# A change to a kernel

A Trainium2 kernel in Tile. Each change is traced through the code before it is run; then its result is given, and at the end why.

## The inputs

From the reference program:

~~~python
kernel_name = 'mk_conv_seq_d2_conv_nchw512_da11cf'
def setup_inputs(seed: int = 0):
    np.random.seed(seed)
    _w = jnp.asarray
    def _rec_inputs():
        import jax
        import jax.numpy as jnp
        _gk = jax.random.key(seed)
        x = -0.0002928 + 1 * jax.random.normal(jax.random.fold_in(_gk, 1), (8, 512, 32, 32), jnp.float32)
        return x
    x = _rec_inputs()
    def _L0_conv_setup():
        import jax, jax.numpy as jnp
        import numpy as np
        import math
        C = 512
        NUM_HEADS = 8
        HEAD_DIM = C // NUM_HEADS
        GROUPS = 8
        EPS = 1e-05
        key = jax.random.key(seed)
        ks = jax.random.split(key, 7)
        B, H, W = (8, 32, 32)
        x = jax.random.normal(ks[0], (B, C, H, W), dtype=jnp.float32)
        gn_scale = jax.random.normal(ks[1], (C,), dtype=jnp.float32) * 0.02 + 1.0
        gn_bias = jax.random.normal(ks[2], (C,), dtype=jnp.float32) * 0.02
        qkv_w = jax.random.normal(ks[3], (3 * C, C), dtype=jnp.float32) / math.sqrt(C)
        qkv_b = jax.random.normal(ks[4], (3 * C,), dtype=jnp.float32) * 0.02
        proj_w = jax.random.normal(ks[5], (C, C), dtype=jnp.float32) / math.sqrt(C)
        proj_b = jax.random.normal(ks[6], (C,), dtype=jnp.float32) * 0.02
        return {'x': x, 'gn_scale': gn_scale, 'gn_bias': gn_bias, 'qkv_w': qkv_w, 'qkv_b': qkv_b, 'proj_w': proj_w, 'proj_b': proj_b}
    _L0_conv_all = _L0_conv_setup()
    _L0_conv_in = {k: v for k, v in _L0_conv_all.items() if k in ('gn_scale', 'gn_bias', 'qkv_w', 'qkv_b', 'proj_w', 'proj_b', )}
    del _L0_conv_all
    def _L1_conv_setup():
        import jax, jax.numpy as jnp
        import numpy as np
        NUM_HEADS = 8
        NUM_GROUPS = 32
        EPS = 1e-05
        key = jax.random.key(seed)
        ks = jax.random.split(key, 7)
        B, C, H, W = (8, 512, 32, 32)
        x = jax.random.normal(ks[0], (B, C, H, W), dtype=jnp.float32)
        gn_w = jnp.ones((C,), dtype=jnp.float32)
        gn_b = jnp.zeros((C,), dtype=jnp.float32)
        qkv_w = jax.random.normal(ks[1], (3 * C, C), dtype=jnp.float32) * (1.0 / np.sqrt(C))
        qkv_b = jnp.zeros((3 * C,), dtype=jnp.float32)
        proj_w = jax.random.normal(ks[2], (C, C), dtype=jnp.float32) * (1.0 / np.sqrt(C))
        proj_b = jnp.zeros((C,), dtype=jnp.float32)
        return {'x': x, 'gn_w': gn_w, 'gn_b': gn_b, 'qkv_w': qkv_w, 'qkv_b': qkv_b, 'proj_w': proj_w, 'proj_b': proj_b}
    _L1_conv_all = _L1_conv_setup()
    _L1_conv_in = {k: v for k, v in _L1_conv_all.items() if k in ('gn_w', 'gn_b', 'qkv_w', 'qkv_b', 'proj_w', 'proj_b', )}
    del _L1_conv_all
    return {
        "x": x,
        "L0_conv_gn_scale": _L0_conv_in["gn_scale"],
        "L0_conv_gn_bias": _L0_conv_in["gn_bias"],
        "L0_conv_qkv_w": _L0_conv_in["qkv_w"],
        "L0_conv_qkv_b": _L0_conv_in["qkv_b"],
        "L0_conv_proj_w": _L0_conv_in["proj_w"],
        "L0_conv_proj_b": _L0_conv_in["proj_b"],
        "L1_conv_gn_w": _L1_conv_in["gn_w"],
        "L1_conv_gn_b": _L1_conv_in["gn_b"],
        "L1_conv_qkv_w": _L1_conv_in["qkv_w"],
        "L1_conv_qkv_b": _L1_conv_in["qkv_b"],
        "L1_conv_proj_w": _L1_conv_in["proj_w"],
        "L1_conv_proj_b": _L1_conv_in["proj_b"],
    }
~~~

## The kernel

This version passes the check below. Parts that the changes do not touch are left out, as marked.

~~~python
import math
from collections import deque
from contextlib import ExitStack
from functools import partial
import concourse.bass as bass
import concourse.tile as tile
from concourse import mybir
from concourse.bass import ts
from concourse.masks import make_identity
F32 = mybir.dt.float32
I32 = mybir.dt.int32
AF = mybir.ActivationFunctionType
# ... lines 13 to 15 left out
P = 128
# ... lines 17 to 19 left out
GAMMA, BETA, QB, KB, VB, PB = range(6)
# ... lines 21 to 23 left out
def fast_path(ctx, tc, x, qkv_wT, proj_wT, vecs, groups, out, flag):
    nc = tc.nc
    B, C, N = x.shape
    CC = C // P
    D = C // HEADS
    NT = N // P
    FD = 512
    NH = N // FD
    H = P // 2
    FD2 = FD // 2
    BL = 32
    SCALE = 1.0 / math.sqrt(D)
    ORDER = (1, 6, 2, 7, 5, 4, 3)
    PART = {1: 0, 7: P, 2: 2 * P, 4: 3 * P, 5: 4 * P, 6: 5 * P, 3: 6 * P}
    RAW = {1: (0, 0), 7: (0, FD2), 4: (2, FD2), 2: (2, 0)}
# ... lines 39 to 45 left out
    vpool = pool("vpool", 1)
    qkpool = pool("qkpool", 1)
    ppool = pool("ppool", 5)
# ... lines 49 to 56 left out
    mids = pool("mids", 1, space=bass.MemoryType.DRAM)
    sbank = [ps.tile([P, 2, FD], F32, tag=f"s{i}", name=f"s{i}") for i in range(2)]
    apair = [ps.tile([P, 2, FD], F32, tag=f"a{i}", name=f"a{i}") for i in range(2)]
    abank = [apair[i // 2][:, i % 2, :] for i in range(4)]
    turns = [t[:, i, :] for i in range(2) for t in (*sbank, *apair)]
# ... lines 62 to 65 left out
    half = const.tile([P, CC], F32, name="half")
    okay = const.tile([P, 2 * BL], F32, name="okay")
    asum = const.tile([P, 2 * B * CC], F32, name="asum")
    slots = [wpool.tile([P, 7, 7 * P], F32, tag=f"w{i}", name=f"w{i}") for i in range(2)]
    xn = xpool.tile([P, CC, N], F32, tag="xn", name="xn")
# ... lines 71 to 79 stand in the diff
    ]
    mid = [mids.tile([C, N], F32, tag=f"mid{b}", name=f"mid{b}") for b in range(B)]
    units = [(l, b) for l in range(2) for b in range(B)]
    def raw(inst):
        return getattr(inst, "ins", inst)
    def gate(*insts):
        n = raw(nc.tensor.nop(nofuse=True))
        for i in insts:
            tc.add_manual_dep(n, name_of(i), DEP, reason="tiles of the PE run independently")
    def follows(inst, other, reason):
        tc.add_manual_dep(raw(inst), name_of(other), DEP, reason=reason)
    seen = {t: deque(maxlen=48) for t in ("s0", "s1", "a0", "a1")}
    def on(engine, inst, tile_name, *banks):
        for other, its_engine, its_banks in seen[tile_name]:
            if its_engine != engine and not set(banks) & set(its_banks):
                tc.declare_no_dep(raw(inst), raw(other), reason="another bank of the pair")
        seen[tile_name].append((inst, engine, banks))
        return inst
# ... lines 98 to 105 left out
    class Left:
        def __init__(self, block, made):
            self.block, self.made = block, made
        def outer(self, k):
            return self.block[:, k - 1, :].rearrange("p (c o) -> p c o", c=2)
        def quarters(self, k):
            return {
                j: (self.block if at < FD else self.made)[:, k - 1, at % FD : at % FD + P]
                for j, at in PART.items()
            }
    left_slots = [Left(t[:, :, :FD], t[:, :, FD:]) for t in slots]
# ... lines 117 to 120 left out
    def load_raw(l, sel, left, ks=tuple(RAW), after=None):
# ... lines 122 to 129 left out
    def mix_left(left, engine=None):
        engine = engine or nc.vector
        add, sub = engine.tensor_add, engine.tensor_sub
        f = {k: left.block[:, k - 1, :] for k in range(1, 8)}
        a11, a21, a12, a22 = (left.block[:, :, i : i + P] for i in range(0, FD, P))
        s1, s2, s4 = (left.made[:, :, i : i + P] for i in range(0, 3 * P, P))
        return [
            partial(add, f[5], f[7], f[4]), partial(sub, f[6], f[5], f[1]),
            partial(sub, f[7], f[1], f[7]), partial(sub, f[3], f[2], f[6]),
        ], [
            partial(add, s1, a21, a22), partial(sub, s2, s1, a11),
            partial(sub, a21, a11, a21), partial(sub, s4, a12, s2),
        ]
# ... lines 143 to 153 stand in the diff
            low, high = whole[:, :2, :], whole[:, 2:, :]
            self.outer = {
                1: low[:, :, :FD], 7: low[:, :, FD:], 2: high[:, :, :FD], 3: high[:, :, FD:],
                5: made[:, 0], 6: made[:, 1], 4: made[:, 2],
            }
            self.views = {
                1: low.rearrange("p c (h q n) -> p h c q n", h=2, q=2),
                2: high.rearrange("p c (h q n) -> p h c q n", h=2, q=2),
                5: made[:, 0:2].rearrange("p f c (q n) -> p f c q n", q=2),
# ... lines 163 to 165 left out
        def mix(self, i):
            f = self.outer
            nc.vector.tensor_sub(
                *((f[5], f[7], f[1]), (f[6], f[3], f[5]), (f[4], f[2], f[6]), (f[7], f[3], f[7]))[i]
            )
        def quarter(self, pair, rooms, engine):
            v = self.views[pair[0]]
            t1, t2, t4 = rooms
            b11, b12, b21, b22 = (v[:, :, c, q, :] for c in range(2) for q in range(2))
            for i, k in enumerate(pair):
                self.inner[k] = {
                    1: b11[:, i], 2: b21[:, i], 3: b22[:, i], 7: b12[:, i],
                    5: t1[:, i], 6: t2[:, i], 4: t4[:, i],
                }
            sub = engine.tensor_sub
# ... lines 181 to 186 stand in the diff
    def singles(t):
        return [t[:, i // 2 : i // 2 + 1, i % 2 * FD2 : (i % 2 + 1) * FD2] for i in range(3)]
    def norm_parts(u, lo=0, hi=CC):
        l, _ = units[u]
        st = {}
        n = hi - lo
        def work(name):
            return small.tile([P, CC], F32, tag=name, name=f"{name}_{u}_{lo}")[:, :n]
# ... lines 195 to 211 left out
        def means(bank, *after):
            grouped(bank, st["mv"][:, :, 0], st["last"], *after)
            d = work("d")
            nc.vector.tensor_sub(d, st["mv"][:, :, 0], bank[:, :n])
            d2 = work("d2")
            nc.vector.tensor_mul(d2, d, d)
            e = st["e"] = work("e")
            st["last"] = nc.vector.tensor_add(e, d2, st["mv"][:, :, 1])
            st["mean"] = work("mean")
            st["read"] = nc.vector.tensor_copy(st["mean"], bank[:, :n])
        def variances(bank, *after):
            grouped(bank, st["e"], st["last"], *after)
            var = st["var"] = work("var")
            st["read"] = nc.vector.tensor_scalar_add(var, bank[:, :n], EPS)
            y = st["y"] = work("y")
            nc.gpsimd.tensor_tensor(y, var, half[:, :n], ALU.pow)
# ... lines 228 to 241 left out
        def apply(c, h):
            cols = xn[:, c, ts(h, FD)]
            nc.scalar.activation(
                cols, cols, AF.Identity,
                bias=st["shift"][:, c - lo : c - lo + 1], scale=st["scale"][:, c - lo : c - lo + 1],
# ... lines 247 to 254 left out
    def norm_first(weights, right):
        bank = sbank[1][:, 0, :]
# ... lines 257 to 283 left out
        def more():
# ... lines 285 to 298 left out
    def block_steps(bank, a, b, tokens, start, stop):
        steps = []
        for i in range(4 if tokens else 2):
            if tokens:
                dst = bank[:, i // 2, (i % 2) * FD2 : (i % 2 + 1) * FD2]
            else:
                dst = bank[:, i, :]
            for c in range(2):
                at, moving = (b, a) if tokens else (a, b)
                steps.append(
                    partial(
                        nc.tensor.matmul, dst, at[:, c, ts(i, P)], moving[:, c, :],
                        start=start and c == 0 and not (tokens and i % 2),
                        stop=stop and c == 1, skip_group_check=True,
                    )
                )
        return steps
    def run(steps):
        for step in steps:
            step()
    class Stream:
        def __init__(self, first):
            self.n, self.tail = first, None
        def close(self, fill=None):
# ... lines 323 to 340 stand in the diff
                on("ACT", n, s, 0)
            part(1, one, s, 0, True)
            seed(q11, 0)
            self.close()
            part(6, one, s, 0)
            seed(q21, 1)
            part(2, q11, m, 0)
            part(7, seventh, s, 1, not keep)
            late = latepool.tile([P, FD2], F32, tag="late", name=f"late_{self.n}")
            on("ACT", nc.scalar.copy(late, seventh), s, 1)
            part(5, one, s, 0)
            seed(q12, 0)
            def tail():
                part(4, q21, m, 1)
                seed(q22, 1)
                part(3, q12, m, 0)
                finish(main, m, late)
            self.tail = tail
    def in_two(cols):
        return cols.rearrange("p (a b) -> p a b", a=2)
    def twice(late):
        return late[:, None, :].to_broadcast([P, 2, FD2])
# ... lines 363 to 372 stand in the diff
                nc.vector.scalar_tensor_tensor(
                    in_two(t[:, 1, :]), in_two(main[:, 1, :]), vec[:, l, bias, 1:2], twice(late),
                    ALU.add, ALU.add,
                ),
                m, 1,
            )
        def u2(main, m, late):
            t = st["u2"] = accpool.tile([P, 2, FD], F32, tag="acc", name=f"u2_{name}")
            on("DVE", nc.vector.tensor_add(t, main, st["p1"]), m, 0, 1)
# ... lines 382 to 388 stand in the diff
                        t[:, i, :], main[:, i, :], step_vec[:, l, bias, i : i + 1], st["u2"][:, i, :],
                        ALU.add, ALU.add,
                    ),
                    m, i,
                )
            add_late(t, late)
        def w(main, m, i):
            t = st["u2"][:, i, :]
            on("DVE", nc.vector.tensor_add(t, main[:, i, :], t), m, i)
        return st, p1, u2, u3, w
    def make_pairs(stream, w, sel, bias, left, early, hook):
        l, _ = units[w.u]
        tiles = getattr(w, sel + "p")
        st, p1, u2, u3, wide = sum_steps(l, bias, f"{sel}_{w.u}", early)
        ready = w.ready
        def first_use(r, h):
            return 4 * NT * r + (NT * h if sel == "q" else NT // 2 * h)
        def result(r, h, more):
            def finish(main, m, late):
                to = tiles[r][:, :, ts(h, FD)]
                made = ready.setdefault(first_use(r, h), [])
                made.append(on("DVE", nc.vector.tensor_add(to, main, st[more]), m, 0, 1))
                made.append(add_late(to, late))
            return finish
        def fifth(main, m, late):
            to = tiles[1][:, :, FD:]
            made = ready.setdefault(first_use(1, 1), [])
            for i in range(2):
                wide(main, m, i)
                made.append(
                    on("DVE", nc.vector.tensor_add(to[:, i, :], main[:, i, :], st["u3"][:, i, :]), m, i)
                )
            made.append(add_late(to, late))
        steps = {
            1: p1, 6: u2, 2: result(0, 0, "p1"), 7: u3, 5: fifth, 4: result(1, 0, "u3"),
            3: result(0, 1, "u2"),
        }
        for k in ORDER:
            if k == 1 and early is not None:
                continue
            def finish(main, m, late, k=k):
# ... lines 430 to 435 stand in the diff
        st, p1, u2, u3, wide = sum_steps(l, PB, f"o_{w.u}")
        add = nc.vector.tensor_add
        res = w.res = {}
        def load(r, h):
            room, tag = {(1, 0): (rbpool, "rb"), (0, 1): (tmppool, "tmp")}.get((r, h), (ppool, "p"))
            t = res[r, h] = room.tile([P, 2, FD], F32, tag=tag, name=f"res{r}{h}_{w.u}")
            nc.sync.dma_start(t, block_rows(src, r, h))
        w.load_res = load
        def take(r, h, main, m, late):
            on("DVE", add(res[r, h], main, res[r, h]), m, 0, 1)
            add_late(res[r, h], late)
        def more(r, h, name):
# ... lines 448 to 462 left out
        def fifth(main, m, late):
            for i in range(2):
                for t in (res[0, 1], res[1, 1]):
                    on("DVE", add(t[:, i, :], main[:, i, :], t[:, i, :]), m, i)
            add_late(res[1, 1], late)
            more(1, 1, "u3")
            store(1, 1)
# ... lines 470 to 474 left out
            store(0, 1)
        steps = {1: first, 6: sixth, 2: second, 7: seventh, 5: fifth, 4: fourth, 3: third}
        def product(k):
            def finish(main, m, late):
                steps[k](main, m, late)
# ... lines 480 to 490 stand in the diff
            return t.rearrange("p a (b o) -> p (a b) o", b=2)
        def result(r, h, bank, more):
            to, cols = w.v[:, ts(h, NT // 2), ts(r, FD2)], of_tokens(bank)
            w.last["v"].append(
                nc.scalar.copy(to, cols) if more is None
                else nc.vector.tensor_add(to, cols, of_tokens(more))
            )
# ... lines 498 to 509 stand in the diff
        run(product(by, 6, True, False))
        u2 = acc("u2")
        nc.vector.tensor_add(u2, by, p1)
        hook("v", 6)
        run(product(bx, 2, False, True))
        result(0, 0, bx, None)
        hook("v", 2)
        run(product(by, 7, False, True))
        u3 = ppool.tile([P, 2, FD], F32, tag="p", name=f"u3_v_{u}")
# ... lines 519 to 526 left out
        steps = product(bz, 3, False, True)
# ... lines 528 to 533 left out
    def project_last(w, wproj, rest):
        l, b = units[w.u]
        dst = mid[b] if l == 0 else out[b]
# ... lines 537 to 545 left out
        for part in rest:
            part()
        for g in range(CC * NH):
            o, h = divmod(g, NH)
            products(g, CC - 1)
            cols = xn[:, o, ts(h, FD)]
            nc.vector.scalar_tensor_tensor(
                cols, turns[g], vec[:, l, PB, o : o + 1], cols, ALU.add, ALU.add
            )
# ... lines 555 to 578 stand in the diff
                for e in range(2):
                    nc.tensor.matmul(
                        bank[e * H : (e + 1) * H, j, :],
                        w.k[pr][j * H : (j + 1) * H, t * P + e * H : t * P + (e + 1) * H],
                        w.q[pr][j * H : (j + 1) * H, ts(qh, FD)],
# ... lines 584 to 586 left out
            p = ppool.tile([P, 2, FD], F32, tag="p", name=f"p_{u}_{s}")
            exp = nc.scalar.activation(p, bank, AF.Exp, scale=SCALE)
            state["exp"].append(exp)
            state["p"].append(p)
            return p
        def products(s):
# ... lines 593 to 604 stand in the diff
                for j in range(2):
                    lo = pr * P + j * D
                    nc.tensor.matmul(
                        banks[r][j * H : (j + 1) * H, :],
                        w.v[rows, t, lo : lo + D],
                        p[rows, j, :],
                        start=(t == 0),
                        stop=(t == NT - 1),
                    )
        def summed(s, p):
            c, t = divmod(s, NT)
            if t == 0:
                state["first"] = p
                return
            acc = state["acc"].get(c)
            if t == 1:
                acc = accpool.tile([P, 2, FD], F32, tag="acc", name=f"acc_{u}_{c}")
                state["acc"][c] = acc
                nc.vector.tensor_add(acc, state["first"], p)
            else:
# ... lines 625 to 633 stand in the diff
            tr = trpool.tile([P, 2, FD], F32, tag="tr", name=f"tr_{u}_{c}")
            nc.vector.transpose(tr, state["acc"].pop(c))
            state["tr"] = tr
        def reduced(c):
            pr, qh = divmod(c, NH)
            if qh == 0:
                state["red"] = small.tile([P, 2, NH, FD // BL], F32, tag="red", name=f"red_{u}_{pr}")
            red = state["red"]
# ... lines 642 to 676 left out
        def divide(pr):
# ... lines 678 to 682 left out
        def add_bias(pr, h):
            cols = ao[:, pr, ts(h, FD)]
            nc.scalar.activation(
                cols, cols, AF.Identity, bias=vec[:, units[u][0], VB, pr : pr + 1]
            )
# ... lines 688 to 692 left out
        for s in range(n_steps):
# ... lines 694 to 702 left out
            if c % NH == 0 and t == 5 and c > 1:
                reciprocals(c // NH - 1)
            if c % NH == 1 and t == 5 and c > 1:
                divide(c // NH - 1)
            if c % NH == 0 and t in (2, 3) and c > 2:
                add_bias(c // NH - 2, t - 2)
            summed(s, p)
# ... lines 710 to 722 stand in the diff
    nc.vector.memset(half, -0.5)
    nc.vector.memset(okay, 1.0)
    load_xn(0, 0, 2)
    nc.scalar.dma_start(gmat[:, 0, :], groups[0])
    load_xn(0, 2)
    nc.scalar.dma_start(gmat[:, 1, :], groups[1])
    nc.sync.dma_start(vec, vecs.rearrange("p (l v c) -> p l v c", l=2, v=6))
    slot_v, slot_q = left_slots
    first = {sel: mix_left(left) for sel, left in (("v", slot_v), ("q", slot_q), ("k", left_first_k))}
# ... lines 732 to 740 left out
    right = Right(xn, xt)
    *between, mixing_v = norm_first(first_weights, right)
    nc.vector.tensor_sub(step_vec, vec[:, :, :, 2:], vec[:, :, :, :2])
    USUAL = {
        "stats": (), "norm": (9, 11, 13, 16),
        "apply": [c * NT + t for c in range(2, 2 + CC) for t in (4, 6)],
    }
    LATE = {
        "stats": (4, 5, 6, 7, 10, 11, 12, 13), "norm": (15, 20, 27, 30),
# ... lines 750 to 759 stand in the diff
        def at(sel, k, *parts):
            hooks.setdefault((sel, k), []).extend(parts)
# ... lines 762 to 773 stand in the diff
            xa, xb = (ppool.tile([P, 2, FD], F32, tag="p", name=f"x{i}_{u}") for i in "ab")
            tmp = tmppool.tile([P, 2, FD], F32, tag="tmp", name=f"xr_{u}")
            rooms = {
                (1, 7): k1[:3], (5, 6): (k1[3], *k0[2:]), (2, 3): (*halves(xa), halves(xb)[0]),
                (4,): singles(tmp),
            }
            for pair in Right.PAIRS:
# ... lines 781 to 804 stand in the diff
                            nc.scalar.activation(
                                t[:, i, :], bank[:, i, :], AF.Identity, bias=vec[:, 0, bias, i : i + 1]
                            )
# ... lines 808 to 814 stand in the diff
            at("v", 4, partial(run, inner_q[3:]), partial(store_image, 0, "q", slot_q))
            at("v", 3, partial(run, outer_k[:2]))
            at("q", 6, partial(run, outer_k[2:]))
            at("q", 2, partial(run, inner_k[:1]))
# ... lines 819 to 831 stand in the diff
            def o_rooms(first_rooms):
                if first_rooms:
                    ta, tb = (trpool.tile([P, 2, FD], F32, tag="tr", name=f"o{i}_{u}") for i in "ab")
                    oa = ppool.tile([P, 2, FD], F32, tag="p", name=f"oa_{u}")
                    rooms = {(5, 6): (*halves(ta), halves(tb)[0]), (1, 7): (halves(tb)[1], *halves(oa))}
                else:
                    ob = ppool.tile([P, 2, FD], F32, tag="p", name=f"ob_{u}")
                    rooms = {(2, 3): (*halves(ob), halves(xt[:, 0])[0]), (4,): singles(xt[:, 1])}
                for pair, room in rooms.items():
                    o_parts[pair] = ro.quarter(pair, room, nc.vector)
# ... lines 842 to 863 stand in the diff
                nxt[1](i // NH, i % NH)
        if u:
            at("q", 1, *(partial(load_image, l, "k", 0, k) for k in ORDER))
            lo = units[old.u][0]
            for k in ORDER:
                at("q", k, partial(load_image, lo, "o", 1, k))
        ahead = u if last else u + 1
        at("k", 5, partial(load_xn, ahead, 0, 2))
        make_pairs(stream, w, "q", QB, lefts["q"], early["q"], hook)
        if u:
            product = project(stream, old, left_slots[1], hook)
# ... lines 875 to 885 left out
        make_pairs(stream, w, "k", KB, lefts["k"], early["k"], hook)
        make = MAKE.get(u)
        if make is not None:
            at("o", 7, partial(load_raw, *make, left_slots[0]))
        if u:
            for k in ORDER:
                product(k)
        wproj = None
        if last:
# ... lines 895 to 903 stand in the diff
            c, t = divmod(s, NT)
            st, stats, aggregate, means, variances, scales, apply, _ = nxt
            pair = (c + 1) % 2
            free = state["free"][pair]
            plan = LATE if u == 0 else USUAL
            if make is not None:
                if t in (3, 6) and c in range(1, 5) and 2 * (c - 1) + (t == 6) < len(making):
                    making[2 * (c - 1) + (t == 6)]()
                elif s == 5 * NT:
                    store_image(*make, left_slots[0])
            nl = units[u + 1][0]
            n, odd = divmod(s - NT, 2)
# ... lines 916 to 941 stand in the diff
        fin = small.tile([P, 2 * B * CC], F32, tag="fin", name="fin", bufs=1)
        nc.vector.tensor_scalar(fin, asum, 0.0, 0.0, ALU.mult, ALU.is_equal)
        low = small.tile([P, 2], F32, tag="low", name="low", bufs=1)
        nc.vector.tensor_reduce(low[:, 0:1], fin, AX.X, ALU.min)
        nc.vector.tensor_reduce(low[:, 1:2], okay, AX.X, ALU.min)
        nc.vector.tensor_mul(both, low[:, 0:1], low[:, 1:2])
    project_last(old, wproj, [*old.finish, verdict])
    nc.tensor.matmul(turns[0][:1, :1], both, ones[:, :1], start=True, stop=True)
    nc.scalar.copy(flag, turns[0][:1, :1])
def general_path(ctx, tc, x, qkv_wT, proj_wT, vecs, groups, out):
    nc = tc.nc
    B, C, N = x.shape
    CC = C // P
    D = C // HEADS
    NT = N // P
    FD = 512
    NH = N // FD
# ... lines 959 to 967 left out
    vpool = pool("vpool", NT)
    qkpool = pool("qkpool", 1)
    ppool = pool("ppool", 2)
# ... lines 971 to 975 left out
        return ps_1.tile([P, FD], F32, tag="bank", name="g" + name)
# ... lines 977 to 1013 left out
        s0 = work("s0")
# ... lines 1015 to 1017 left out
        s1 = work("s1")
# ... lines 1019 to 1053 left out
        for pr in range(CC):
# ... lines 1055 to 1139 left out
def attention_blocks_kernel(tc, x, qkv_wT, proj_wT, vecs, groups, out):
    nc = tc.nc
    with tc.tile_pool(name="flag", bufs=1) as keep:
# ... lines 1143 to 1150 left out
def kernel(**inputs):
# ... lines 1152 to 1155 left out
    B, C, H, W = given["x"].shape
# ... lines 1157 to 1196 left out
~~~

## The check

Each version is built for the chip and then run in the instruction-level simulator with its race detector on. The run must end, and the outputs must be finite and agree with the reference within bounds. A version can fail by a data race, a semaphore race, a deadlock, NaN or inf, wrong values, a read of memory that it has not written, or a refusal by the build. The simulator fills memory that was never written with NaN and refuses most reads of bytes that still belong to an earlier tile. Tile gives a tile its slot at its first write; tiles of one tag take their slots in the order in which the code first writes them, while other ready work may be reordered; a deadlock over slots is found when the kernel is built. The race detector takes semaphore waits and drains, with what follows from them, as order. Queue order serves between TensorE's matmuls and transposes, except in the row-tile case below; on another engine it does not order a compute instruction's write after an earlier compute instruction's read, whatever the distance. It also counts as data races, when nothing orders them, two engines on one PSUM bank and 32-partition quadrant, reads included; two matmuls from different row tiles of one tiling mode into one bank and quadrant; and two Pool instructions in which different Q7 cores both read or both write the same 16 partitions, the cores being counted from each operand's start partition. A wait on an engine's compute instruction covers its earlier compute instructions. Most reads of SBUF or PSUM bytes last written under another tensor's name are refused, padding included.

## Change 1, to the kernel above

~~~diff
--- before.py
+++ after.py
@@ -71,9 +71,12 @@
     xt = xpool.tile([P, 3, 2, FD], F32, tag="xt", name="xt")
     ao = aopool.tile([P, CC, N], F32, tag="ao", name="ao")
     ot = aopool.tile([P, 3, 2, FD], F32, tag="ot", name="ot")
+    q_pairs, k_pairs = (
+        [qkpool.tile([P, 2, N], F32, tag=f"{sel}{r}", name=f"{sel}{r}") for r in range(2)] for sel in "qk"
+    )
     images = [
         {
-            sel: mids.tile([P, 7, FD if sel == "v" else 7 * P], F32, tag=f"i{sel}{l}", name=f"i{sel}{l}")
+            sel: mids.tile([P, 7, 7 * P], F32, tag=f"i{sel}{l}", name=f"i{sel}{l}")
             for sel in "qkvo"
         }
         for l in range(2)
@@ -143,11 +146,9 @@
     def store_image(l, sel, left):
         to = images[l][sel]
         nc.sync.dma_start(to[:, :, :FD], left.block)
-        if sel != "v":
-            nc.sync.dma_start(to[:, :, FD:], left.made)
+        nc.sync.dma_start(to[:, :, FD:], left.made)
     def load_image(l, sel, slot, k):
-        image = images[l][sel]
-        return nc.sync.dma_start(slots[slot][:, k - 1, : image.shape[2]], image[:, k - 1, :])
+        return nc.sync.dma_start(slots[slot][:, k - 1, :], images[l][sel][:, k - 1, :])
     class Right:
         PAIRS = ((2, 3), (5, 6), (1, 7), (4,))
         def __init__(self, whole, made):
@@ -181,6 +182,16 @@
             return [
                 partial(sub, t1, b12, b11), partial(sub, t2, b22, t1), partial(sub, t4, b21, t2),
                 partial(sub, b12, b22, b12),
+            ]
+        def single(self, k, rooms, engine, kept=None):
+            v, (t1, t2, t4) = self.outer[k], rooms
+            b11, b12, b21, b22 = (v[:, c, q * FD2 : (q + 1) * FD2] for c in range(2) for q in range(2))
+            b7 = b12 if kept is None else kept
+            self.inner[k] = {1: b11, 2: b21, 3: b22, 7: b7, 5: t1, 6: t2, 4: t4}
+            sub = engine.tensor_sub
+            return [
+                partial(sub, t1, b12, b11), partial(sub, t2, b22, t1), partial(sub, t4, b21, t2),
+                partial(sub, b7, b22, b12),
             ]
     def halves(t):
         return [t[:, :, i : i + FD2] for i in range(0, t.shape[2], FD2)]
@@ -323,18 +334,25 @@
             tail, self.tail = self.tail, fill
             if tail is not None:
                 tail()
-        def product(self, a, b, keep, finish):
+        def product(self, a, b, keep, finish, tokens=False):
             i = self.n % 2
             self.n += 1
             main, aux, m, s = apair[i], sbank[1 - i], f"a{i}", f"s{1 - i}"
             one, seventh = aux[:, 0, :FD2], aux[:, 1, :FD2]
             q11, q12, q21, q22 = (main[:, r, ts(h, FD2)] for r in range(2) for h in range(2))
             def part(j, dst, tile_name, bank, start=False):
-                on(
-                    "PE",
-                    nc.tensor.matmul(dst, a[j], b[j], start=start, stop=j != 1, skip_group_check=True),
-                    tile_name, bank,
-                )
+                for to, at, moving in (
+                    [(dst[:, ts(i, P)], b[j][:, ts(i, P)], a[j]) for i in range(2)]
+                    if tokens else [(dst, a[j], b[j])]
+                ):
+                    on(
+                        "PE",
+                        nc.tensor.matmul(
+                            to, at, moving, start=start, stop=j != 1, skip_group_check=True
+                        ),
+                        tile_name, bank,
+                    )
+                    start = False
             def seed(dst, bank):
                 n = nc.scalar.copy(dst, one)
                 on("ACT", n, m, bank)
@@ -363,10 +381,20 @@
     def add_late(t, late):
         cols = in_two(t[:, 1, :])
         return nc.gpsimd.tensor_add(cols, cols, twice(late))
+    def by_rows(t):
+        return t.rearrange("p r (t o) -> p r t o", o=P)
+    def add_late_v(to, late):
+        cols = to[:, 1].rearrange("p (a t) o -> p a t o", a=2)
+        parts = late.rearrange("p (t o) -> p t o", o=P)[:, None].to_broadcast([P, 2, 2, P])
+        return nc.gpsimd.tensor_add(cols, cols, parts)
     def sum_steps(l, bias, name, early=None):
         st = {"p1": early}
         def p1(main, m, late):
             t = st["p1"] = accpool.tile([P, 2, FD], F32, tag="acc", name=f"p1_{name}")
+            if bias is None:
+                on("ACT", nc.scalar.copy(t[:, 0, :], main[:, 0, :]), m, 0)
+                on("DVE", nc.vector.tensor_add(in_two(t[:, 1, :]), in_two(main[:, 1, :]), twice(late)), m, 1)
+                return
             on("DVE", nc.vector.tensor_scalar_add(t[:, 0, :], main[:, 0, :], vec[:, l, bias, 0:1]), m, 0)
             on(
                 "DVE",
@@ -382,7 +410,9 @@
             add_late(t, late)
         def u3(main, m, late):
             t = st["u3"] = accpool.tile([P, 2, FD], F32, tag="acc", name=f"u3_{name}")
-            for i in range(2):
+            if bias is None:
+                on("DVE", nc.vector.tensor_add(t, main, st["u2"]), m, 0, 1)
+            for i in range(0 if bias is None else 2):
                 on(
                     "DVE",
                     nc.vector.scalar_tensor_tensor(
@@ -430,6 +460,39 @@
                 steps[k](main, m, late)
                 hook(sel, k)
             stream.product(left.quarters(k), w.right.inner[k], k == 3, finish)
+    def stream_values(stream, w, left, hook):
+        st, p1, u2, u3, wide = sum_steps(None, None, f"v_{w.u}")
+        def block(r, h):
+            return w.v[:, ts(h, NT // 2), ts(r, FD2)].rearrange("p t (r o) -> p r t o", o=P)
+        def result(r, h, more):
+            def finish(main, m, late):
+                to = block(r, h)
+                w.last["v"].append(
+                    on("DVE", nc.vector.tensor_add(to, by_rows(main), by_rows(st[more])), m, 0, 1)
+                )
+                w.last["v"].append(add_late_v(to, late))
+            return finish
+        def fifth(main, m, late):
+            to = block(1, 1)
+            for i in range(2):
+                wide(main, m, i)
+                w.last["v"].append(
+                    on(
+                        "DVE",
+                        nc.vector.tensor_add(to[:, i], by_rows(main)[:, i], by_rows(st["u3"])[:, i]),
+                        m, i,
+                    )
+                )
+            w.last["v"].append(add_late_v(to, late))
+        steps = {
+            1: p1, 6: u2, 2: result(0, 0, "p1"), 7: u3, 5: fifth, 4: result(1, 0, "u3"),
+            3: result(0, 1, "u2"),
+        }
+        for k in ORDER:
+            def finish(main, m, late, k=k):
+                steps[k](main, m, late)
+                hook("v", k)
+            stream.product(left.quarters(k), w.right.inner[k], k == 3, finish, True)
     def project(stream, w, left, hook):
         l, b = units[w.u]
         src, dst = source_of(w.u), mid[b] if l == 0 else out[b]
@@ -480,11 +543,9 @@
                 hook("o", k)
             stream.product(left.quarters(k), w.right_o.inner[k], k == 3, finish)
         return product
-    def make_values(w, left, banks, hook, between=None, behind=None):
+    def make_values(w, left, banks, hook, between, behind):
         bx, by, bz = banks
         u = w.u
-        w.v = vpool.tile([P, NT, C], F32, tag="v", name=f"v_{u}")
-        w.last["v"] = []
         def product(bank, k, start, stop):
             return block_steps(bank, left.outer(k), w.right.outer[k], True, start, stop)
         def of_tokens(t):
@@ -498,12 +559,12 @@
         def acc(name):
             return accpool.tile([P, 2, FD], F32, tag="acc", name=f"{name}_v_{u}")
         steps = product(bx, 1, True, False)
-        run(steps[:6])
-        if between is not None:
-            between()
+        run(steps[:2])
+        between[0]()
+        run(steps[2:6])
+        between[1]()
         run(steps[6:])
-        if behind is not None:
-            behind()
+        behind()
         p1 = acc("p1")
         nc.scalar.copy(p1, bx)
         hook("v", 1)
@@ -555,24 +616,30 @@
             nc.sync.dma_start(dst[o * P : (o + 1) * P, ts(h, FD)], cols)
     def attention(w, at_step):
         u = w.u
+        g = u % 2
+        final = u + 1 == 2 * B
         n_chunks = CC * NH
         n_steps = n_chunks * NT
         state = {"exp": [], "p": [], "free": [[], []], "acc": {}}
         tmps = tmppool.tile([P, 2, FD], F32, tag="tmp", name=f"tmp_{u}")
+        def banks_of(c):
+            pair = (c + g) % 2
+            return abank[2 * pair : 2 * pair + 2]
+        state["banks"] = banks_of
         def scores(s):
             c, t = divmod(s, NT)
             pr, qh = divmod(c, NH)
             if s < 6:
-                bank = (*sbank, apair[1])[s % 3]
+                bank = (sbank[g], sbank[1 - g], apair[1 - g])[s % 3]
                 before = state["exp"][s - 3 : s - 2] if s >= 3 else []
             elif s == n_steps - 1:
-                bank = apair[0]
+                bank = apair[g]
                 before = state["free"][0]
             else:
-                bank = sbank[s % 2]
+                bank = sbank[(s + g) % 2]
                 before = [state["exp"][s - (3 if s < 8 else 2)]]
             if s < 3:
-                before = before + [i for i, _, _ in seen[("s0", "s1", "a1")[s]]]
+                before = before + [i for i, _, _ in seen[(f"s{g}", f"s{1 - g}", f"a{1 - g}")[s]]]
             before = before + w.ready.get(s, [])
             gate(*before)
             for j in range(2):
@@ -593,12 +660,12 @@
             p = state["p"][s]
             c, t = divmod(s, NT)
             pr, qh = divmod(c, NH)
-            banks = abank[2 * (c % 2) : 2 * (c % 2) + 2]
+            banks = banks_of(c)
             before = [state["exp"][s]]
             if t == 0:
                 before += state["free"][c % 2]
             if s == 0:
-                before += w.last["v"] + [i for i, _, _ in seen["a0"]]
+                before += w.last["v"] + [i for i, _, _ in seen[f"a{g}"]]
             gate(*before)
             for r in range(2):
                 rows = slice(r * H, (r + 1) * H)
@@ -625,9 +692,12 @@
                 nc.vector.tensor_add(acc, acc, p)
         def evacuate(c):
             pr, qh = divmod(c, NH)
-            banks = abank[2 * (c % 2) : 2 * (c % 2) + 2]
+            banks = banks_of(c)
             tmp = tmps[:, c % 2, :]
-            i0 = nc.scalar.copy(tmp, banks[0])
+            if c == n_chunks - 1 and not final:
+                i0 = nc.vector.tensor_copy(tmp, banks[0])
+            else:
+                i0 = nc.scalar.copy(tmp, banks[0])
             i1 = nc.vector.tensor_add(ao[:, pr, ts(qh, FD)], banks[1], tmp)
             state["free"][c % 2] = [i0, i1]
         def transposed(c):
@@ -710,13 +780,17 @@
             at_step(s, state)
         products(n_steps - 1)
         evacuate(n_chunks - 1)
-        for h in range(NH):
-            add_bias(CC - 2, h)
         transposed(n_chunks - 1)
         reduced(n_chunks - 1)
         def bias_last():
             for h in range(NH):
                 add_bias(CC - 1, h)
+        def bias_before():
+            for h in range(NH):
+                add_bias(CC - 2, h)
+        if final:
+            bias_before()
+        w.bias_before = bias_before
         w.finish = [partial(reciprocals, CC - 1), partial(divide, CC - 1), bias_last]
         w.right_o = Right(ao, ot)
     nc.vector.memset(ones, 1.0)
@@ -750,10 +824,11 @@
         "apply": (32, 33, 36, 38, 39, 41, 43, 44),
     }
     MAKE = {1: (1, "v"), 2: (1, "q"), 3: (1, "k"), 4: (1, "o")}
-    old = None
+    old = high = None
     for u in range(2 * B):
         w = Unit()
-        w.u, w.right, w.last, w.ready = u, right, {}, {}
+        w.u, w.right, w.last, w.ready, w.high = u, right, {"v": []}, {}, high
+        w.v = vpool.tile([P, NT, C], F32, tag="v", name=f"v_{u}")
         l, _ = units[u]
         last = u + 1 == 2 * B
         hooks = {}
@@ -762,12 +837,8 @@
         def hook(sel, k):
             for part in hooks.get((sel, k), ()):
                 part()
-        for sel in "qk":
-            pairs = [
-                qkpool.tile([P, 2, N], F32, tag=f"{sel}{r}", name=f"{sel}_{u}_{r}") for r in range(2)
-            ]
-            setattr(w, sel + "p", pairs)
-            setattr(w, sel, [pairs[pr // 2][:, pr % 2, :] for pr in range(CC)])
+        w.qp, w.kp = q_pairs, k_pairs
+        w.q, w.k = ([pairs[pr // 2][:, pr % 2, :] for pr in range(CC)] for pairs in (q_pairs, k_pairs))
         parts = {}
         def make_rooms():
             k0, k1 = (halves(t) for t in w.kp)
@@ -781,24 +852,32 @@
                 parts[pair] = right.quarter(pair, rooms[pair], nc.gpsimd)
         def part_of(pair, *which):
             return lambda: [parts[pair][i]() for i in which]
-        at("v", 1, make_rooms, partial(right.mix, 3))
-        at("v", 6, part_of((1, 7), 0, 1, 2))
-        at("v", 2, partial(right.mix, 2), part_of((5, 6), 0, 1, 2))
-        at("v", 7, part_of((1, 7), 3), part_of((2, 3), 0, 1, 2))
-        at("v", 5, part_of((5, 6), 3), part_of((4,), 0, 1, 2))
-        at("v", 4, part_of((4,), 3))
-        at("v", 3, part_of((2, 3), 3))
+        def alone(t, row, i):
+            return t[:, row, i * FD2 : (i + 1) * FD2]
+        def in_k(*which):
+            return [alone(w.kp[r], row, i) for r, row, i in which]
+        if u == 0:
+            at("v", 1, make_rooms, partial(right.mix, 3))
+            at("v", 6, part_of((1, 7), 0, 1, 2))
+            at("v", 2, partial(right.mix, 2), part_of((5, 6), 0, 1, 2))
+            at("v", 7, part_of((1, 7), 3), part_of((2, 3), 0, 1, 2))
+            at("v", 5, part_of((5, 6), 3), part_of((4,), 0, 1, 2))
+            at("v", 4, part_of((4,), 3))
+            at("v", 3, part_of((2, 3), 3))
+        else:
+            right.mix(3)
+            right.mix(2)
+            run(w.high[2:])
+            run(right.single(7, in_k((1, 0, 2), (1, 0, 3), (1, 1, 2)), nc.gpsimd))
+            run(right.single(5, in_k((1, 1, 3), (1, 0, 0), (1, 0, 1)), nc.gpsimd))
+            at("v", 6, partial(run, right.single(4, in_k((1, 1, 0), (1, 1, 1), (0, 1, 3)), nc.gpsimd)))
         lefts = {"v": left_slots[0], "q": left_slots[1], "k": left_slots[0] if u else left_first_k}
         early = {"q": None, "k": None}
         behind = None
         if u == 0:
             def behind():
                 for sel, bias, bank in (("q", QB, apair[0]), ("k", KB, sbank[1])):
-                    steps = block_steps(bank, lefts[sel].outer(1), right.outer[1], False, True, True)
-                    run(steps[:2])
-                    if sel == "q":
-                        between[1]()
-                    run(steps[2:])
+                    run(block_steps(bank, lefts[sel].outer(1), right.outer[1], False, True, True))
                     t = early[sel] = ppool.tile([P, 2, FD], F32, tag="p", name=f"p1_{sel}_{u}")
                     def copies(t=t, bank=bank, bias=bias):
                         for i in range(2):
@@ -808,7 +887,7 @@
                     hooks[("v", 1)].insert(0, copies)
             (outer_q, inner_q), (outer_k, inner_k) = first["q"], first["k"]
             hooks[("v", 1)].insert(1, partial(run, mixing_v[2:]))
-            at("v", 6, partial(run, outer_q[:2]), partial(store_image, 0, "v", slot_v))
+            at("v", 6, partial(run, outer_q[:2]))
             at("v", 2, partial(run, outer_q[2:]))
             at("v", 7, partial(run, inner_q[:2]))
             at("v", 5, partial(run, inner_q[2:3]))
@@ -819,13 +898,15 @@
             at("q", 7, partial(run, inner_k[1:2]))
             at("q", 4, partial(run, inner_k[2:3]))
             at("q", 3, partial(run, inner_k[3:]), partial(store_image, 0, "k", left_first_k))
-            outer_o, inner_o = mix_left(left_slots[0])
-            at("q", 6, partial(load_raw, 0, "o", left_slots[0]))
-            at("k", 6, partial(run, outer_o[:2]))
-            at("k", 2, partial(run, outer_o[2:]))
-            at("k", 7, partial(run, inner_o[:1]))
-            at("k", 4, partial(run, inner_o[1:2]))
-            at("k", 3, partial(run, inner_o[2:]), partial(store_image, 0, "o", left_slots[0]))
+            inner_v = mix_left(slot_v, nc.gpsimd)[1]
+            for k, part in zip((1, 2, 5, 3), inner_v):
+                at("q", k, part)
+            at("q", 3, partial(store_image, 0, "v", slot_v), partial(load_raw, 0, "o", slot_q))
+            outer_o, inner_o = mix_left(slot_q)
+            at("k", 2, partial(run, outer_o[:2]))
+            at("k", 7, partial(run, outer_o[2:]))
+            at("k", 4, partial(run, inner_o[:2]))
+            at("k", 3, partial(run, inner_o[2:]), partial(store_image, 0, "o", slot_q))
         else:
             reciprocals, divide, bias_last = old.finish
             ro, o_parts = old.right_o, {}
@@ -842,22 +923,25 @@
             def o_part(pair, *which):
                 return lambda: [o_parts[pair][i]() for i in which]
             at("v", 6, reciprocals)
-            at("v", 7, partial(ro.mix, 0))
-            at("v", 5, divide, bias_last)
-            at("v", 3, partial(ro.mix, 1))
-            at("q", 1, partial(o_rooms, True), partial(ro.mix, 3))
-            at("q", 6, partial(ro.mix, 2))
-            at("q", 2, o_part((5, 6), 0, 1))
-            at("q", 7, o_part((5, 6), 2, 3))
-            at("q", 4, o_part((1, 7), 0, 1))
-            at("q", 3, o_part((1, 7), 2, 3))
+            at("v", 4, divide, old.bias_before, bias_last)
+            at("v", 3, partial(ro.mix, 0))
+            at("q", 1, partial(o_rooms, True), partial(ro.mix, 1))
+            at("q", 6, partial(ro.mix, 3))
+            at("q", 2, partial(ro.mix, 2))
+            at("q", 7, o_part((5, 6), 0, 1))
+            at("q", 4, o_part((5, 6), 2, 3))
+            at("q", 3, o_part((1, 7), 0, 1))
+            at("k", 1, o_part((1, 7), 2, 3))
             at("k", 2, partial(o_rooms, False), o_part((4,), 0, 1, 2, 3))
             at("k", 4, o_part((2, 3), 0, 1))
             at("k", 3, o_part((2, 3), 2, 3))
-        stream = Stream(0 if u else 1)
-        banks = (apair[0], sbank[0], apair[1]) if u else (apair[1], sbank[0], apair[0])
-        rest_of_v = make_values(w, lefts["v"], banks, hook, between[0] if u == 0 else None, behind)
-        stream.close(rest_of_v)
+        stream = Stream((u + 1) % 2)
+        if u == 0:
+            stream.close(
+                make_values(w, lefts["v"], (apair[1], sbank[0], apair[0]), hook, between, behind)
+            )
+        else:
+            stream_values(stream, w, lefts["v"], hook)
         nxt = norm_parts(u + 1) if not last else None
         def stats_of(*which):
             for i in which if nxt is not None else ():
@@ -895,9 +979,24 @@
             wproj = slots[0].rearrange("p k o -> p (k o)")[:, : CC * C].rearrange("p (c o) -> p c o", c=CC)
             nc.sync.dma_start(wproj, proj_wT[1].rearrange("(c p) o -> p c o", p=P))
         right = Right(xn, xt) if not last else None
+        mixing = {}
+        if not last:
+            first_1 = right.single(1, [alone(w.kp[0], *at) for at in ((0, 0), (0, 1), (1, 0))], nc.vector)
+            first_6 = right.single(
+                6, [alone(w.kp[0], *at) for at in ((1, 1), (0, 2), (1, 2))], nc.vector, alone(w.kp[0], 0, 3)
+            )
+            mixing.update(zip((44, 46, 47, 52), first_1))
+            mixing.update(zip((54, 55, 59, 60), first_6))
+            mixing[43] = partial(right.mix, 0)
+            mixing[50] = partial(right.mix, 1)
+            high = []
+            def begin_high(high=high, right=right):
+                xa, xb = (ppool.tile([P, 2, FD], F32, tag="p", name=f"x{i}_{u + 1}") for i in "ab")
+                high.extend(right.quarter((2, 3), (*halves(xa), halves(xb)[0]), nc.gpsimd))
+                run(high[:2])
         making = [] if last else [None] * 8
         if make is not None:
-            making = [part for parts_of in mix_left(left_slots[0])[: 1 if make[1] == "v" else 2] for part in parts_of]
+            making = [part for parts_of in mix_left(left_slots[0]) for part in parts_of]
         def at_step(s, state):
             if nxt is None:
                 return
@@ -916,26 +1015,28 @@
             if not odd and 0 <= n < 7:
                 follows(load_image(nl, "q", 1, ORDER[n]), state["exp"][-1], "one after the other")
             n, odd = divmod(s - 5 * NT - 2, 2)
-            if not odd and 0 <= n < 7:
+            if not odd and 0 <= n < 7 and u:
                 follows(load_image(nl, "v", 0, ORDER[n]), state["exp"][-1], "one after the other")
             if s in plan["stats"]:
                 stats_of(plan["stats"].index(s))
             if s == plan["norm"][0]:
                 aggregate()
             elif s == plan["norm"][1]:
-                means(abank[2 * pair], *free)
+                means(state["banks"](pair)[0], *free)
                 free[:] = [st["read"]]
             elif s == plan["norm"][2]:
-                variances(abank[2 * pair], *free)
+                variances(state["banks"](pair)[0], *free)
                 free[:] = [st["read"]]
             elif s == plan["norm"][3]:
                 scales()
             elif s in plan["apply"]:
                 apply(*divmod(plan["apply"].index(s), NH))
-            elif s in (6 * NT + 2, 7 * NT + 3):
-                right.mix(s // NT - 6)
+            elif s in mixing:
+                mixing[s]()
         stream.close()
         attention(w, at_step)
+        if not last:
+            begin_high()
         old = w
     both = const.tile([P, 1], F32, name="both")
     def verdict():
~~~

### Trace

1. Hunks in order.
- `q_pairs`, `k_pairs`: tags q0, q1, k0, k1 become single tiles for the whole kernel. The "v" image widens to `7 * P` (DRAM).
- `store_image`/`load_image` move all 896 columns for every `sel`.
- `Right.single`: seven `[P, 256]` operands for one factor.
- `Stream.product` gains `tokens`: two 128-column matmuls per part, `start` on the first only.
- New `by_rows`, `add_late_v` (Pool), and bias-free `p1`/`u3`.
- `stream_values` writes `w.v` through the stream.
- `make_values` calls both `between` parts and no longer allocates `w.v`.
- `attention`: banks flip with `g = u % 2`; the last evacuate goes to DVE; `bias_before` is deferred.
- Unit loop: rooms move into `w.kp`; u == 0 makes "o" in `slot_q`; `Stream((u + 1) % 2)`; `mixing`; `begin_high` allocates two tiles of tag "p".

2. PSUM flags with `tokens`. `part(1, one, s, 0, True)` starts on columns 0:128, which clears the bank's bits. Columns 128:256 then overwrite, and parts 6 and 5 add. Part 7 with `not keep` behaves the same way in bank 1. Shapes: stationary `b[j][:, ts(i, P)]` is [128,128], moving `a[j]` is [128,128].

3. Unstarted parts. Parts 2, 4, 3 add onto ACT seeds in `main`, and part 7 at k == 3 accumulates without a start. The Trainium skill, "PSUM — Partial Sum Buffer", says such a matmul adds only where the bit is set. Are all needed bits set?
- Token parts cover the same columns as the old ones.
- `apair[0]` and `apair[1]` are fully written by the attention products: both `j` halves, 512 columns.
- `means(state["banks"](pair)[0])` with `pair = (c + 1) % 2` picks `(c + 1 + g) % 2`, the idle pair. The next chunk restarts it at `t == 0`, well before the end.
- The last score fills both banks of `apair[g]`.
- k == 3 is product 7 of each group; same parity, hence same `aux`, as product 5, whose started part 7 set columns 0:256.
Every addressed column has its bit.

4. Bank parity. u = 0: `Stream(1)`, q and k skip k = 1, so 12 products, the last on `apair[0]`; g = 0. u ≥ 1: v, q, k, o give 28 products, the last on index `u % 2 = g`. Attention's s = 0, 1, 2 use `s{g}`, `s{1-g}`, `a{1-g}` and gate on the matching `seen` names; products(0) gates on `a{g}`. Chunk 6 uses `apair[g]`, and `state["free"][0]` guards the score at s = 63 there. Chunk 7 uses `apair[1-g]`. The next stream starts at `(u + 2) % 2 = g`, with `aux = sbank[1-g]`, while s = 62 used `sbank[g]`. Attention instructions are not in `seen`, so no `declare_no_dep` removes their tracked order; the flip is consistent.

5. The last evacuate. `tensor_copy(tmp, banks[0])` and the add from `banks[1]` are both DVE with one PSUM input each, which is legal.

6. Rooms in `w.kp`, written (tile, row, quarter). `first_1` uses (0,0,0), (0,0,1), (0,1,0). `first_6` uses (0,1,1), (0,0,2), (0,1,2), kept (0,0,3). Factor 4 uses (0,1,3), (1,1,0), (1,1,1). Factor 7 uses (1,0,2), (1,0,3), (1,1,2). Factor 5 uses (1,1,3), (1,0,0), (1,0,1). That is 16 distinct rooms of 16.
- Scores read `kp[0]` for pr 0, 1, steps 0 to 31; the first write is at s = 44.
- `kp[1]` rooms are written after attention.
- Same tensor name throughout, so no stale-name read.

7. Do k results overwrite rooms still needed? k results land in `kp[0][:, :, :512]` at finish 2, `kp[1][:, :, 512:]` at 5, `kp[1][:, :, :512]` at 4, and `kp[0][:, :, 512:]` at 3. A finish runs in the tail, during the next product.
- Finish 2 hits rooms of factors 1 and 6, both done.
- Finish 5 hits 7 and 5; product 4 is running and uses (1,1,0), (1,1,1), (0,1,3).
- Finish 4 follows its own parts; product 3 uses `xa`/`xb`.
No live room is hit.

8. In-place `b7` against the mixes.
- `mix(0)` at 43 reads f7, f1; `first_1[3]` alters f1 at 52.
- `mix(1)` at 50 writes f6, read from 54. `kept` spares f6 for `mix(2)`.
- `mix(2)` reads f2 and `mix(3)` reads f3; both precede `run(w.high[2:])`, whose last step alters f2 and f3.
- f5 is altered in `single(5)`, after `mix(1)`.
- The `elif` chain: USUAL apply is 20, 22, 28, 30, 36, 38, 44, 46; LATE ends 43, 44. The line between 750 and the printed `"apply"` belongs to LATE, so at u = 0 steps 43 and 44 are apply steps.

9. That overlap needs following. The branches are `elif s in plan["apply"]` and then `elif s in mixing`, one chain. At u = 0, s = 43 applies index 6 and s = 44 applies index 7, so `mixing[43]` (`right.mix(0)`) and `mixing[44]` (`first_1[0]`) never run. With USUAL, s = 44 and 46 are apply steps, so `first_1[0]` and `first_1[1]` never run for u ≥ 1 either. Both plan tables are printed as unchanged context.

10. Consequences at u = 0, g = 0.
- `first_1[0]` should write t1 = (0,0,0). That room holds k values under the same name, so s = 46 computes t2 from finite, wrong data.
- `mix(0)` should write f5 = `made[:, 0]` = `xt[:, 0]`. `mix(1)` at s = 50 reads it for `f[6] = f[3] - f[5]`.
- Was `xt[:, 0]` written before? Unit 0's own `right = Right(xn, xt)` used factor 5 in its products, so it holds unit 0's f5, written under the name `xt`. The lines that wrote it, in `norm_first`, are left out, but the passing version reads `outer[5]` in `make_values`.
So the reads are legal and finite, and unit 1's factors 5, 6, 4 and part of 1 come from unit 0's data. For u ≥ 1, inner 5, 2... of factor 1 use stale k as t1 and t2, and t4 follows from t2. Errors are of the size of the activations in v, q and k.

11. Can this become NaN or inf? The stale k values are of order 1, so corrupted q and k stay of order a few units. The scaled scores of 64 terms stay far below the 88 at which exp overflows, for most plausible magnitudes. The final `flag` tests finiteness of `asum` and takes in the minimum of `okay`; the use of the flag and the meaning of `okay` are left out.

12. Slots of tag "p", 5 buffers. `xa`, `xb` are first written after attention, when the `p` tiles drain, and live until k product 3. `oa` comes at q, `ob` at k 2, and `u3_v` is gone for u ≥ 1; the set is that of before, begun earlier. The `res` load points are left out. `w.v` (one slot) is first written at finish 2, after the previous reads.

13. Remaining places. At u = 0 `inner_v` runs after the v products have read `slot_v`; the v load is skipped because slot 0 already holds it. "o" is loaded raw into `slot_q` after the last q product. `add_late_v` runs on SBUF operands from partition 0; its 4-dimensional views are the main build risk. `bias_before` follows `divide(CC - 2)` and precedes `ro.mix(0)`.

14. Weighing. The skipped `mixing` steps at 43, 44 and 46 are certain on every schedule, read only written bytes of the same name, and give finite wrong operands from unit 1 on. A refusal over the 4-dimensional views or a slot deadlock is possible but unsupported by printed lines. The forecast is wrong values.

Verdict before the run: it gives wrong values (chance of passing: 7 in 100).

### Result

The version read memory that it had not written, or went out of bounds.

~~~text
RuntimeError: Attempt to read data for sbuf tensor w0_118 (id: 14) accessed memory that's uninitialized
~~~

## Trying a fix

The message reports a read of unwritten bytes in `w0_118`, the tile `slots[0]` under `slot_v`. At u = 0 `zip((1, 2, 5, 3), inner_v)` hangs `add(s1, a21, a22)` on hook ("q", 1). Because `early["q"]` is set, `make_pairs` skips k == 1, hook included. So `s1`, columns 512:640 of `w0`, is never written; hook ("q", 2) computes `s2` from it, and the widened `store_image` would store it. A repair has to run `inner_v[0]` before the part that computes `s2` from `s1`. Hook 6 is the first that runs, and it keeps the list in order. Scheduled work is lost at one more place: as step 9 found, `elif s in mixing` drops 43 and 44 at u = 0, and 44 and 46 later; an independent `if` runs them.

~~~diff
--- before.py
+++ after.py
@@ -900,5 +900,5 @@
             at("q", 3, partial(run, inner_k[3:]), partial(store_image, 0, "k", left_first_k))
             inner_v = mix_left(slot_v, nc.gpsimd)[1]
-            for k, part in zip((1, 2, 5, 3), inner_v):
+            for k, part in zip((6, 2, 5, 3), inner_v):
                 at("q", k, part)
             at("q", 3, partial(store_image, 0, "v", slot_v), partial(load_raw, 0, "o", slot_q))
@@ -1032,5 +1032,5 @@
             elif s in plan["apply"]:
                 apply(*divmod(plan["apply"].index(s), NH))
-            elif s in mixing:
+            if s in mixing:
                 mixing[s]()
         stream.close()
~~~

With hook 6, `s1` is written before `s2` reads it, and all three quarters of `made` exist before the store at ("q", 3). The independent `if` restores `mix(0)` and the dropped parts of `first_1`; their inputs are normalized by then. The rooms in `kp[0]` are free after step 31. Remaining risks are a slot deadlock over tag "p" and a hidden race in the streamed values, neither shown by printed lines. A pass is likelier than not. Chance of passing: 80 in 100.

The patched version passed the check.

The run confirms that the two hunks together pass; it was not repeated on a chip. Moving key 1 to 6 cures the refused read: a part that never ran now runs, on the hook that also runs `outer_k[2:]`. The independent `if` restores the steps that the shared chain dropped.

## Why change 1 failed

A part placed on a hook runs only if the hook fires, and most reads of bytes that nothing has written are refused. The first follows from the `continue` in `make_pairs`, the second from the check. Before the change, ("q", 1) served only u ≥ 1, and "v" stored no `made` part. A chip would be harmed too: leftover bytes would spread into layer 0's quarters 5, 6 and 3 of "v".

The trace in hindsight. Step 13 passed the place: "At u = 0 `inner_v` runs after the v products have read `slot_v`". It assumed that all four hooks fire. Step 4 had already recorded "q and k skip k = 1"; setting that beside `zip((1, 2, 5, 3), inner_v)` shows the gap in unit 0, before any `mixing` step.

The second finding, in steps 9 and 10, counts the overlap correctly: USUAL applies at 44 and 46, LATE at 43 and 44, all keys of `mixing`. Two details slip. Step 10's "inner 5, 2..." should be inner 5 and 6, the keys of `t1` and `t2` in `single`; step 6's first write at s = 44 never runs in the failing version, as step 9 shows.

Step 14 forecast wrong values from this. The reported read comes earlier, and the patched version mends both places. Step 11 noted that the use of `flag` is left out, a gap that step 14 did not weigh.

In step 3, k == 3 is product 6, not 7, of the q and k groups at u = 0; the parity argument still holds. Step 8 speaks of a line between 750 and the printed `"apply"`; there is none, since the hunk at line 750 begins with that `"apply"` line, which belongs to `LATE`, as the step says.

To carry over. When a change registers work on keyed hooks such as `at(sel, k, part)`, check for the unit in question that each key's firing site is reached, including loops that `continue` past a key, and find the writer of each part's inputs.
